# A change to a kernel

A Trainium2 kernel in Tile. Each change is traced through the code before it is run; then its result is given, and at the end why.

## The inputs

From the reference program:

~~~python
kernel_name = 'mk_conv_seq_d2_conv_nchw64_a5f704'
~~~

The reference program's inputs, by name, type and shape:

~~~text
x: float32 [8, 64, 64, 64]
L0_conv_wq: float32 [64, 64]
L0_conv_bq: float32 [64]
L0_conv_wk: float32 [64, 64]
L0_conv_bk: float32 [64]
L0_conv_wv: float32 [64, 64]
L0_conv_bv: float32 [64]
L1_conv_move1: float32 [1, 64, 1, 1]
L1_conv_w1: float32 [64, 64, 1, 1]
L1_conv_cb1: float32 [64]
L1_conv_gamma1: float32 [64]
L1_conv_beta1: float32 [64]
L1_conv_rm1: float32 [64]
L1_conv_rv1: float32 [64]
L1_conv_move3: float32 [1, 64, 1, 1]
L1_conv_w3: float32 [64, 64, 3, 3]
L1_conv_cb3: float32 [64]
L1_conv_gamma3: float32 [64]
L1_conv_beta3: float32 [64]
L1_conv_rm3: float32 [64]
L1_conv_rv3: float32 [64]
L1_conv_move5: float32 [1, 64, 1, 1]
L1_conv_w5: float32 [64, 64, 5, 5]
L1_conv_cb5: float32 [64]
L1_conv_gamma5: float32 [64]
L1_conv_beta5: float32 [64]
L1_conv_rm5: float32 [64]
L1_conv_rv5: float32 [64]
L1_conv_gw: float32 [64, 16]
L1_conv_gb: float32 [64]
~~~

## The kernel

This version passes the check below. Parts that the changes do not touch are left out, as marked.

~~~python
from contextlib import ExitStack
import concourse.bass as bass
import concourse.tile as tile
from concourse import mybir
from concourse._compat import with_exitstack
from concourse.masks import make_identity
F32 = mybir.dt.float32
BF16 = mybir.dt.bfloat16
I32 = mybir.dt.int32
AF = mybir.ActivationFunctionType
ALU = mybir.AluOpType
AX = mybir.AxisListType
PSUM = bass.MemoryType.PSUM
P = 128
C = 64
HH = 64
N = HH * HH
KS = (1, 3, 5)
QB = 512
NQ = N // QB
NK = N // P
ROWS = QB // HH
SPLIT = [slice(0, 224), slice(224, QB)]
H = C
# ... lines 25 to 31 left out
def conv_seq_kernel(ctx, tc, x, wqv, wk, wv, w1, w3, w5, wtap, gw, out):
# ... lines 33 to 35 left out
    of = out.rearrange("b c h w -> (b c) (h w)")
    img = [slice(0, C), slice(C, P)]
    cp = ctx.enter_context(tc.tile_pool(name="const", bufs=1))
# ... lines 39 to 41 left out
    fp = ctx.enter_context(tc.tile_pool(name="fp", bufs=1))
    sm = ctx.enter_context(tc.tile_pool(name="small", bufs=2))
    dp = ctx.enter_context(tc.tile_pool(name="dram", bufs=2, space=bass.MemoryType.DRAM))
    ps_s = ctx.enter_context(tc.tile_pool(name="ps_s", bufs=2, space=PSUM))
    ps_a = ctx.enter_context(tc.tile_pool(name="ps_a", bufs=1, space=PSUM))
    ps_m = ctx.enter_context(tc.tile_pool(name="ps_m", bufs=2, space=PSUM))
    def m_tile(name):
        return ps_m.tile([P, QB], F32, tag="m", name=name)
    def x_tile(name):
        return xp.tile([P, N], F32, tag="x", name=f"x_{name}")
    def load_x(name, rows, queues=(nc.sync,)):
        xt = x_tile(name)
        for c in range(4):
            cols = bass.ts(c, N // 4)
# ... lines 56 to 82 left out
    ones = cp.tile([P, P], F32, tag="ones", name="ones")
    nc.vector.memset(ones, 1.0)
    ident = cp.tile([P, P], F32, tag="ident", name="ident")
    make_identity(nc, ident)
# ... lines 87 to 112 left out
    bv2 = cp.tile([P, 1], F32, tag="bv2", name="bv2")
    ngb = cp.tile([P, 1], F32, tag="ngb", name="ngb")
    inv = cp.tile([P, 3], F32, tag="inv", name="inv")
    def warm(n):
        t = m_tile("warm")
        for _ in range(n):
            nc.tensor.matmul(t[:, 0:P], ones, ones, start=True, stop=True)
    def projection():
        t = m_tile("mm_p")
        nc.tensor.matmul(t[:, 0:P], wq_s, wk_s, start=True, stop=True)
        nc.vector.tensor_copy(mm, t[:, 0:P])
    def key_bias():
        t = m_tile("kb_p")
        nc.tensor.matmul(t[:, 0:1], wk_s, bq_s, start=True, stop=True)
        nc.vector.tensor_copy(kb, t[:, 0:1])
    def vectors():
        nc.vector.tensor_scalar(inv, rv, BN_EPS, None, ALU.add)
        nc.vector.tensor_scalar(bv2, bv_s, 2.0, None, ALU.mult)
        nc.vector.tensor_scalar(ngb, gb_s, -1.0, None, ALU.mult)
        nc.scalar.activation(inv, inv, AF.Sqrt)
        nc.scalar.activation(lim[:, 2:3], ones[:, 0:1], AF.Exp)
    sf = cp.tile([P, 3], F32, tag="sf", name="sf")
    nm = cp.tile([P, 3], F32, tag="nm", name="nm")
    def weight_mean(n):
        one = slice(n, n + 1)
        nc.vector.tensor_reduce(nm[:, one], w_all[:, taps[n]], AX.X, ALU.add, negate=True)
        nc.vector.tensor_scalar(nm[:, one], nm[:, one], 1.0 / (C * KS[n] ** 2), None, ALU.mult)
    def weight_scale(n):
        one = slice(n, n + 1)
        nc.vector.tensor_reduce(
            sf[:, one], w_all[:, taps[n]], AX.X, ALU.add, apply_absolute_value=True
        )
        nc.vector.tensor_scalar(sf[:, one], sf[:, one], 1.0 / (C * KS[n] ** 2), None, ALU.mult)
# ... lines 146 to 149 left out
    def norms():
        nc.vector.reciprocal(inv, inv)
        nc.vector.tensor_tensor(inv, inv, gamma, ALU.mult)
        nc.vector.tensor_tensor(scale, inv, sf, ALU.mult)
        for i, (n, f) in enumerate(((1, 1 / 24), (2, 1 / 360), (2, 1 / 45))):
            nc.vector.tensor_scalar(frac[:, i : i + 1], scale[:, n : n + 1], f, None, ALU.mult)
        nc.vector.tensor_tensor(sh3, cb, rm, ALU.subtract)
        nc.vector.tensor_tensor(sh3, sh3, inv, ALU.mult)
        nc.vector.tensor_tensor(sh3, sh3, beta, ALU.add)
        nc.vector.tensor_reduce(shift, sh3, AX.X, ALU.add)
    diag = cp.tile([C, 3, C], F32, tag="diag", name="diag")
    nmb = cp.tile([P, 3, C], F32, tag="nmb", name="nmb")
    def mean_rows():
        for n in range(3):
            nc.vector.tensor_scalar(diag[:, n, :], ident[0:C, 0:C], nm[0:C, n : n + 1], None, ALU.mult)
    def mean_rows_out():
        pm = m_tile("nmb_p")
        nc.tensor.matmul(
            pm[:, 0 : 3 * C], ones[0:C, :], diag.rearrange("p n c -> p (n c)"), start=True, stop=True
        )
        nc.vector.tensor_copy(nmb, pm[:, 0 : 3 * C].rearrange("p (n c) -> p n c", c=C))
    def centre(n):
        ws = w_tap[:, FIRST[n] : FIRST[n + 1], :]
        nc.vector.tensor_tensor(
            ws, ws, nmb[:, n : n + 1, :].broadcast_to([P, len(TAPS[n]), C]), ALU.add
        )
    def weight_signs(n):
        nc.scalar.activation(
            wt[:, FIRST[n] : FIRST[n + 1], :], w_tap[:, FIRST[n] : FIRST[n + 1], :], AF.Sign
        )
    def tap_row(k, r):
        at = FIRST[k // 2] + k * r
        return wt[:, at : at + k, :].rearrange("p k c -> p (k c)")
    def weight_combinations(k):
        tt, ts, stt = nc.vector.tensor_tensor, nc.vector.tensor_scalar, nc.vector.scalar_tensor_tensor
        w, g = wc[k], [tap_row(k, r) for r in range(k)]
        e, o = (w[:, k + 1 + i, :] for i in range(2))
        def ones_():
            tt(e, g[0], g[2], ALU.add)
            if k == 5:
                tt(e, e, g[4], ALU.add)
                tt(o, g[1], g[3], ALU.add)
            tt(w[:, 0, :], e, o if k == 5 else g[1], ALU.add)
            tt(w[:, 1, :], e, o if k == 5 else g[1], ALU.subtract)
            if k == 5:
                ts(w[:, 0:2, :], w[:, 0:2, :], 5.0, None, ALU.mult)
        def twos(i, g):
            stt(e, g[k - 1], 4.0, g[k - 3], ALU.mult, ALU.add)
            if k == 5:
                stt(e, e, 4.0, g[0], ALU.mult, ALU.add)
                stt(o, g[3], 4.0, g[1], ALU.mult, ALU.add)
            for f in (2.0, -2.0):
                stt(w[:, i, :], o if k == 5 else g[1], f, e, ALU.mult, ALU.add)
                i += 1
        def ends():
            ts(e, g[0], 15.0 if k == 5 else 1.0, None, ALU.mult)
            ts(o, g[k - 1], -15.0 if k == 5 else 4.0, None, ALU.mult)
        steps = [ones_, lambda: twos(2, g)]
        if k == 5:
            steps.append(lambda: twos(4, g[::-1]))
        return steps + [ends]
    class Pair:
        def __init__(self, name, xt):
            self.name, self.x = name, xt
            self.xs = sm.tile([P, 8], F32, tag="xs", name=f"xs_{name}")
            self.q, self.x2, self.s, self.y1, self.acc, self.o = {}, {}, {}, {}, {}, {}
            self.sides = []
            self.es, self.r, self.joint, self.sc, self.gap, self.t = {}, {}, None, None, None, None
        def tile(self, pool, tag, i, shape=(P, QB), dtype=F32):
            return pool.tile(list(shape), dtype, tag=tag, name=f"{tag}_{self.name}_{i}")
        def mean_part(self, c, cols, scalar=False):
            if scalar:
                junk = sm.tile([P, N // 4], BF16, tag="cl", name=f"mean_{self.name}_{c}")
                nc.scalar.activation(
                    junk[:, 0 : cols.stop - cols.start],
                    self.x[:, cols],
                    AF.Identity,
                    accum_out=self.xs[:, c : c + 1],
                )
            else:
                nc.vector.tensor_reduce(self.xs[:, c : c + 1], self.x[:, cols], AX.X, ALU.add)
        def mean_sum(self, parts=4):
            self.xm = self.tile(sm, "xm", 0, (P, 1))
            nc.vector.tensor_reduce(self.xm, self.xs[:, 0:parts], AX.X, ALU.add)
        def mean_scores(self):
            self.pm = m_tile(f"pm_{self.name}")
            for b in range(2):
                nc.tensor.matmul(
                    self.pm[img[b], 0:1], mm[img[b], img[b]], self.xm[img[b]], start=True, stop=True
                )
# ... lines 240 to 245 stand in the diff
            self.v = self.tile(xp, "v", 0, (P, NK, P))
            wx = self.wx = self.tile(sm, "wx", 0, (P, C + 2))
            for b in range(2):
                nc.vector.tensor_copy(wx[img[b], 0:C], wv_s[img[b], img[b]])
# ... lines 250 to 255 stand in the diff
            nc.vector.tensor_copy(q[img[0]], self.pq[0][img[0]])
            nc.scalar.copy(q[img[1]], self.pq[1][img[1]])
        def early_values(self):
            pv = self.pv = acc_banks(f"pv_{self.name}_e")
            for i in range(4):
                for h in range(2):
                    for b in range(2):
                        nc.tensor.matmul(
                            pv[b][img[h], i * C : (i + 1) * C],
                            self.x[img[b], bass.ds(i * P + h * H, H)],
                            self.wx[img[b], 0:C],
                            start=True,
                            stop=True,
                        )
        def early_values_out(self):
            for b in range(2):
# ... lines 272 to 294 stand in the diff
            for b in range(2):
                nc.scalar.activation(
                    e[:, b, :], ps[:, b, :], AF.Exp, scale=1.0 / 8.0, bias=self.add[:, b, j, 1:2]
                )
            return e
        def early_unary(self):
            self.eu = self.tile(sm, "eu", 0, (P, 2, NK))
            nc.scalar.activation(self.eu[:, :, 0:4], self.add[:, :, :, 0], AF.Exp)
        def mean_to_queries(self, qb):
            q = self.q[qb]
            nc.vector.tensor_scalar(q, q, self.mx, None, ALU.subtract)
        def values(self, g, unary=True):
            pv = ps_s.tile([P, 2, QB], F32, tag="s", name=f"pv_{self.name}_{g}")
            w = C + 1
            for i in range(4):
                for h in range(2):
                    for b in range(2):
                        nc.tensor.matmul(
                            pv[img[h], b, i * w : (i + 1) * w],
                            self.x[img[b], bass.ds((4 * g + i) * P + h * H, H)],
                            self.wx[img[b], 0:w],
                            start=True,
                            stop=True,
                        )
            pvv = pv[:, :, 0 : 4 * w].rearrange("p b (t c) -> p b t c", c=w)
            nc.scalar.copy(
                self.v[:, 4 * g : 4 * g + 4, :].rearrange("p t (b c) -> p b t c", b=2),
                pvv[:, :, :, 0:C],
            )
            if unary:
                if g == 0:
                    self.eu = self.tile(sm, "eu", 0, (P, 2, NK))
                nc.scalar.activation(
                    self.eu[:, :, 4 * g : 4 * g + 4], pvv[:, :, :, C], AF.Exp
                )
        def unary_part(self, g):
            t = self.tile(sm, "cl", g)
            tv = t.rearrange("p (t b c) -> p b t c", b=2, c=C)
            nc.vector.tensor_tensor(
                tv,
                self.v[:, 4 * g : 4 * g + 4, :].rearrange("p t (b c) -> p b t c", b=2),
                self.eu[:, :, 4 * g : 4 * g + 4].unsqueeze(3).broadcast_to([P, 2, 4, C]),
                ALU.mult,
            )
            if g == 0:
                self.vu = t
            else:
                if g == 1:
                    old, self.vu = self.vu, self.tile(fp, "vu", 0)
                else:
                    old = self.vu
                nc.vector.tensor_tensor(self.vu, old, t, ALU.add)
        def unary_sum(self):
            for w in (2 * P, P):
# ... lines 349 to 369 stand in the diff
            for b in range(2):
                nc.vector.tensor_scalar(wu[img[b], img[b]], ones[img[b], 0:C], u[img[b]], None, ALU.mult)
            us = self.tile(sm, "us", 0, (P, NQ))
            ux = self.tile(sm, "ux", 0, (P, NQ))
            um = self.tile(sm, "um", 0, (P, NQ))
            def logits(nb, again):
                pu = m_tile(f"pu_{self.name}_{nb}_{again}")
                nc.tensor.matmul(pu, wu, self.x[:, bass.ts(nb, QB)], start=True, stop=True)
                return pu
            for nb in range(NQ):
                nc.vector.tensor_reduce(um[:, nb : nb + 1], logits(nb, 0), AX.X, ALU.max)
            top = self.tile(sm, "top", 0, (P, 1))
            nc.vector.tensor_reduce(top, um, AX.X, ALU.max, negate=True)
            for nb in range(NQ):
                one = slice(nb, nb + 1)
                eu = self.tile(sm, "cl", f"e{nb}")
                nc.scalar.activation(eu, logits(nb, 1), AF.Exp, bias=top, accum_out=us[:, one])
                nc.vector.scalar_tensor_tensor(
                    eu, eu, 1.0, self.x[:, bass.ts(nb, QB)], ALU.mult, ALU.mult, accum_out=ux[:, one]
                )
            su = self.tile(sm, "su", 1, (P, 1))
            xu = self.tile(sm, "xu", 0, (P, 1))
            nc.vector.tensor_reduce(su, us, AX.X, ALU.add)
            nc.vector.tensor_reduce(xu, ux, AX.X, ALU.add)
            nc.vector.reciprocal(su, su)
            nc.vector.tensor_tensor(xu, xu, su, ALU.mult)
            po = m_tile(f"pw_{self.name}")
            nc.tensor.matmul(po[:, 0:1], wv_s, xu, start=True, stop=True)
            self.ou = self.tile(sm, "ou", 0, (P, 1))
            nc.vector.tensor_tensor(self.ou, po[:, 0:1], bv2, ALU.add)
        def check(self, r, i, sides=(0, 1)):
            w = r.shape[-1]
            for side in sides:
                if w <= 8:
                    junk = self.tile(sm, "ck", f"{i}_{side}", (P, 8), BF16)
                else:
                    junk = self.tile(fp, "rc", f"ck_{i}_{side}", dtype=BF16)
                nc.scalar.activation(
                    junk[:, 0:w],
                    r,
                    AF.Sign,
                    bias=lim[:, side : side + 1],
                    scale=1.0 - 2.0 * side,
                    accum_out=fit[:, side, i : i + 1],
                )
        def query_tiles(self, qb, two=None):
            self.pq = (two or misc_banks)(f"pq_{self.name}_{qb}")
        def queries(self, qb, b):
            nc.tensor.matmul(
                self.pq[b][img[b], :],
                mm[img[b], img[b]],
                self.x[img[b], bass.ts(qb, QB)],
                start=True,
                stop=True,
            )
        def queries_out(self, qb):
            q = self.q[qb] = self.tile(sm, "q", qb)
            nc.vector.tensor_scalar(q[img[0]], self.pq[0][img[0]], self.mx[img[0]], None, ALU.subtract)
            nc.scalar.activation(q[img[1]], self.pq[1][img[1]], AF.Identity, bias=self.nmx[img[1]])
        def copy_x(self, qb, row):
            self.xc = self.tile(fp, "xc", qb, (P, SPLIT[1].stop - SPLIT[1].start))
            for b in range(2):
                c = SPLIT[1 - b]
                nc.sync.dma_start(
                    out=self.xc[img[1 - b], 0 : c.stop - c.start],
                    in_=xf[row + b * C : row + b * C + C, qb * QB + c.start : qb * QB + c.stop],
                )
        def split_queries(self, qb, b, h):
            c = SPLIT[h]
            w = c.stop - c.start
            data = self.x[img[b], bass.ts(qb, QB)][:, c] if h == b else self.xc[img[h], 0:w]
            nc.tensor.matmul(
                self.pq[h][img[b], 0:w], mm[img[h], img[h]], data, start=True, stop=True
            )
        def split_queries_out(self, qb):
            q = self.q[qb] = self.tile(sm, "q", qb)
            data = [self.pq[h][:, 0 : c.stop - c.start] for h, c in enumerate(SPLIT)]
            nc.vector.tensor_scalar(q[:, SPLIT[0]], data[0], self.mx, None, ALU.subtract)
            nc.scalar.activation(q[:, SPLIT[1]], data[1], AF.Identity, bias=self.nmx)
        def scores(self, qb, j, neg=None, part=(slice(0, QB), 1), exp=True):
# ... lines 450 to 453 left out
            for i in range(n):
                for h in range(2):
                    for b in range(2):
                        nc.tensor.matmul(
                            ps[img[h], b, i * w : (i + 1) * w],
                            self.x[img[b], bass.ds((n * j + i) * P + h * H, H)],
# ... lines 460 to 465 left out
            if neg is not None:
                for b in range(2):
                    nc.tensor.matmul(ps[:, b, :], ones[img[b], :], neg[img[b], :], start=False, stop=True)
# ... lines 469 to 487 left out
        def summed(self, qb, j, e, dram=False):
# ... lines 489 to 492 left out
            elif j == 1:
                self.es[qb] = self.tile(sm, "es", qb, (P, 2, QB))[:, :, 0 : e.shape[-1]]
# ... lines 495 to 503 left out
        def add_in_dram(self, qb, e, first=False):
# ... lines 505 to 529 left out
        def fold_last(self, qb):
            t = self.parts[:, 0, :]
            nc.vector.tensor_reduce(
                rec, t.rearrange("p (k i) -> p k i", i=32), AX.X, ALU.add
            )
            nc.vector.reciprocal(rec, rec)
# ... lines 536 to 545 left out
        def sums_wide(self, qb, part=(slice(0, QB), 1)):
            cols, n = part
            w = cols.stop - cols.start
            sums = m_tile(f"su_{self.name}_{qb}_{cols.start}")
            es = self.es.pop(qb)
            for i in range(n):
                for b in range(2):
                    nc.tensor.matmul(
                        sums[img[b], 0:w],
                        ones[:, 0:C],
# ... lines 556 to 560 left out
        def reciprocals_wide(self, qb, cols):
            if cols.start == 0:
                self.r[qb] = self.tile(fp, "r", qb)
            for a in range(cols.start, cols.stop, P):
                c = slice(a, min(a + P, cols.stop))
                sums, at = self.sums_p
                nc.vector.reciprocal(self.r[qb][:, c], sums[:, c.start - at : c.stop - at])
# ... lines 568 to 572 left out
        def finish(self, qb, cols=slice(0, QB)):
            x2 = self.x2[qb][:, cols]
            nc.vector.tensor_tensor(x2, x2, self.r[qb][:, cols], ALU.mult)
            nc.vector.scalar_tensor_tensor(
                x2, x2, self.ou, self.x[:, bass.ts(qb, QB)][:, cols], ALU.add, ALU.add
# ... lines 578 to 580 left out
        def join_blocks(self):
            y = [self.tile(sm, "cl", f"j{p}", (P, 2 * QB), BF16) for p in (P, C)]
            self.joint = y, self.tile(sm, "es", "j", (P, 2 * QB))
            for i in range(2):
                cols = bass.ts(i, QB)
                self.y1[NQ - 2 + i] = [t[:, cols] for t in y]
                self.s[NQ - 2 + i] = self.joint[1][:, cols]
        def signs(self, qb, r0=0, r1=ROWS, copy=nc.sync.dma_start):
            if qb not in self.y1:
                self.y1[qb] = [
                    sm.tile([p, QB], BF16, tag=f"y{p}", bufs=4, name=f"y{p}_{self.name}_{qb}")
# ... lines 592 to 620 left out
        def combine(self, k, y, d, f, t):
# ... lines 622 to 631 left out
            def plus_minus(i, a, by, b):
                for r in range(2):
# ... lines 634 to 636 left out
                    else:
                        stt(out, a, by, b, ALU.mult, op)
            if k == 5:
                d, d4 = d
                def differences():
                    tt(d, y[:, 0:10, :], y[:, 2:12, :], ALU.subtract)
                    nc.vector.tensor_scalar(d4, d, 4.0, None, ALU.mult)
# ... lines 644 to 647 left out
                def second():
                    stt(f[:, 2], pairs(y, 3), -9.0, f[:, 2], ALU.mult, ALU.add)
                    tt(f[:, 3], pairs(d4, 0), pairs(d4, 4), ALU.add)
                def third():
                    stt(ends(f), pairs(d, 2), -17.0, f[:, 3], ALU.mult, ALU.add)
                    plus_minus(0, one(2, 1), None, one(2, 0))
                def fourth():
                    for r in range(2):
                        stt(
                            t[:, 4 + 2 * r : 6 + 2 * r, :], one(0, 0), 2.0 - 4.0 * r, one(0, 1), ALU.mult, ALU.add
# ... lines 658 to 660 left out
            def differences():
                tt(d[:, 0:8, :], y[:, 0:8, :], y[:, 2:10, :], ALU.subtract)
                stt(f[:, 0], pairs(y, 1), -4.0, pairs(y, 3), ALU.mult, ALU.add)
                plus_minus(0, one(0, 1), None, one(0, 0))
            def last():
                a = pairs(d, 1)
                for r in range(2):
                    stt(
                        t[:, 4 + 2 * r : 6 + 2 * r, :], a[:, :, 0:w], 4.0 * r - 2.0, a[:, :, w:], ALU.mult, ALU.subtract
                    )
                stt(ends(f), pairs(d, 0), 4.0, pairs(d, 2), ALU.mult, ALU.subtract)
# ... lines 672 to 720 left out
        def gap_column(self):
            if self.gap is None:
                self.gap, self.n_gaps = self.tile(sm, "gap", 0, (P, 2 * NQ)), 0
# ... lines 724 to 728 left out
        def hold(self, z, i, n, by, vector=False):
# ... lines 730 to 734 left out
            if vector:
                nc.vector.tensor_scalar(out, z, frac[:, by : by + 1], None, ALU.mult)
            else:
                nc.scalar.activation(out, z, AF.Identity, scale=frac[:, by : by + 1])
        def join(self, z, i, n):
            out = self.t[:, i : i + n, :].rearrange("p n w -> p (n w)")
            nc.vector.scalar_tensor_tensor(out, z, frac[:, 1:2], out, ALU.mult, ALU.add)
# ... lines 742 to 751 left out
        def end_products(self, qb):
            sv = self.s[qb].rearrange("p (q r) -> p q r", q=2)
            for n, at in ((6, 0), (7, 3 * HH)):
                out = sv[:, :, at : at + HH]
                nc.vector.scalar_tensor_tensor(
                    out, self.t[:, n, :].rearrange("p (q w) -> p q w", w=HH), 6.0, out, ALU.mult, ALU.add
                )
            self.t = None
        def add_pair(self, qb, n):
            sv = self.s[qb].rearrange("p (q i r) -> p q i r", q=2, i=2)
            x = self.pairs[:, n].rearrange("p q i w -> p q (i w)")
            for i, by in enumerate(((-4.0, -4.0), (1.0, 4.0), (1.0, 0.25))[n]):
                gap = dict(accum_out=self.gap_column()) if n == 2 else {}
                out = sv[:, :, i, :]
                nc.vector.scalar_tensor_tensor(out, x, by, out, ALU.mult, ALU.add, **gap)
        def rows(self, qb):
            return qb * ROWS, ROWS, self.y1[qb]
        def joint_rows(self, r0, r1):
            y = [t[:, r0 * HH : r1 * HH] for t in self.joint[0]]
            return N // HH - 2 * ROWS + r0, r1 - r0, y
        def conv_tap(self, rows, z, b, h, n, i, first, last):
# ... lines 773 to 775 left out
            else:
                r, c = TAPS[n][i]
                src = sy[n][0] if h == b else (self.sc3, self.sc)[n - 1]
                data = src[img[h], bass.ds(r0 + r, nr), c : c + HH]
# ... lines 780 to 786 left out
        def convs_out(self, rows, z, n, late=False):
# ... lines 788 to 800 left out
            for h in range(len(z[n])):
                gap = dict(accum_out=self.gap_column()) if n == 2 and (late or h == 1) else {}
                if late and (n, h) == (2, 0):
                    side = self.tile(fp, ("vu", "xc")[len(self.sides)], "late", (P, w))
# ... lines 805 to 808 left out
                else:
                    nc.vector.scalar_tensor_tensor(
                        s, z[n][h][:, 0:w], scale[:, n : n + 1], s, ALU.mult, ALU.add, **gap
# ... lines 812 to 815 left out
        def gate_mean(self):
            self.ga = self.tile(sm, "ga", 0, (P, 1))
            self.n_mean = self.n_gaps
            nc.vector.tensor_reduce(self.ga, self.gap[:, 0 : self.n_gaps], AX.X, ALU.add)
        def gate_logits(self):
            self.pg = m_tile(f"pg_{self.name}")
# ... lines 822 to 834 left out
        def gate_out(self):
            self.gt = self.tile(sm, "gt", 0, (P, 1))
            nc.scalar.activation(self.gt, self.pg[:, 0:1], AF.Exp, bias=ngb, scale=-1.0 / N)
            nc.vector.tensor_scalar(self.gt, self.gt, 1.0, None, ALU.add)
            nc.vector.reciprocal(self.gt, self.gt)
        def store(self, qb, rows, parts=1):
            s, x2, w = self.s.pop(qb), self.x2.pop(qb), QB // parts
            for i in range(parts):
                c = bass.ts(i, w)
                nc.vector.scalar_tensor_tensor(s[:, c], s[:, c], self.gt, x2[:, c], ALU.mult, ALU.add)
# ... lines 845 to 871 left out
        for at in range(max(len(seq) for seq in seqs.values())):
# ... lines 873 to 893 left out
    def mix_rows(q, c):
# ... lines 895 to 917 left out
        for _, h, b, (n, i, _) in order:
            if n == ("q",):
                q[0].split_queries(q[1], b, h)
            elif n == (1,):
                if left[n] == 2:
                    p.z1 = m_tile(f"z{p.name}_{qb}_1")
                p.conv_tap((r0, ROWS, y), [[p.z1]], b, 0, 0, 0, True, True)
            else:
                if banks5 is None:
                    banks5 = score_banks(f"z{p.name}_{qb}_5")
                if n[0] == 3:
                    if acc is None:
                        acc = acc_banks(f"z{p.name}_{qb}_3")
                    z = acc[n[1] // 4][:, bass.ts(n[1] % 4, 2 * HH)]
                elif n[1] in (4, 5):
                    z = banks5[0][:, bass.ts(n[1] - 4, 2 * HH)]
                elif n[1] < 4:
                    z = banks5[1][:, bass.ts(n[1], 2 * HH)]
                else:
                    if ends is None:
                        ends = m_tile(f"z{p.name}_{qb}_5e")
                    z = ends[:, bass.ts(n[1] - 6, 2 * HH)]
                p.row_product(z, b, *n, i)
            left[n] -= 1
            if left[n] > 0:
                continue
            if n == ("q",):
                q[0].split_queries_out(q[1])
            elif n == (3, 5):
                p.hold(acc[1][:, 0 : 4 * HH], 6, 2, 0, True)
            elif n == (5, 3):
                p.hold(banks5[0][:, 0 : 4 * HH], 4, 2, 2)
            elif n == (3, 3):
                p.hold(acc[0], 0, 4, 0)
        if c is not None:
            p.join(ends[:, 0 : 4 * HH], 6, 2)
            p.join(banks5[1], 0, 4)
    def one_bank(name):
        return [m_tile(name)]
    def banks(pool, tag):
        def two(name):
            t = pool.tile([P, 2, QB], F32, tag=tag, name=name)
            return [t[:, 0, :], t[:, 1, :]]
        return two
    quarters = [slice(c * N // 4, (c + 1) * N // 4) for c in range(4)]
    score_banks = banks(ps_s, "s")
    def score_tiles(name):
        return [ps_s.tile([P, 2, QB], F32, tag="s", name=f"{name}_{h}")[:, 0, :] for h in range(2)]
    def acc_banks(name):
        return [ps_a.tile([P, QB], F32, tag=f"acc{h}", name=f"{name}_{h}") for h in range(2)]
    def misc_banks(name):
        return [m_tile(f"{name}_{h}") for h in range(2)]
    def rows_of(pr):
        return slice(pr * P, (pr + 1) * P)
    def attend(pairs, early):
        pending = None
        n_blocks = n_pairs * NQ
        def block(g):
            return pairs[g // NQ], g % NQ
        def rows(g):
            return pairs[g // NQ], pairs[g // NQ].rows(g % NQ)
        def plan(g):
            at = {}
            def put(i, f, *a):
                at.setdefault(i, []).append((f, a))
            pr, qb = divmod(g, NQ)
            def nx():
                return pairs[pr + 1]
            if g >= 1:
                p, b = block(g - 1)
                put(0, p.weighted_out, b)
                put(0, p.send, b)
                put(0, p.gather, b)
            def both():
                q = block(g + 1) if g + 1 < n_blocks else None
                mix_rows(q, rows(g - 3) if g >= 3 else None)
            if g >= 1:
                put(0, both)
# ... lines 996 to 1001 stand in the diff
                put(1 if pr else 3, pairs[g // NQ].unary_out)
            if g == 1:
                put(5, mean_rows_out)
            if g >= 3:
                p3, b3 = block(g - 3)
                put(1, p3.begin_rows, b3)
                put(2, p3.sums_of_pairs)
                put(3, p3.odd_powers)
                put(3, p3.end_products, b3)
                put(4, p3.add_pair, b3, 0)
                put(8, p3.add_pair, b3, 1)
                put(9, p3.add_pair, b3, 2)
            if g >= 1:
                put(5, p.fold_first, b)
                put(6, p.fold, b)
                put(7, p.fold_last, b)
                put(8, p.spread, b)
                put(9, p.check_block, b, 0)
                put(11, p.check_block, b, 1)
                at0 = 13 if g < n_blocks - 1 else 11
                put(at0, p.added, b)
                put(at0 + 2, p.finish, b)
                put(at0 + (3 if g < n_blocks - 1 else 4), p.signs_wide, b, 2)
                put(at0 + (5 if g < n_blocks - 1 else 6), p.signs_wide, b, 1)
                put(at0 + 7, p.signs, b)
            if g + 2 < n_blocks:
                put(2, lambda: block(g + 2)[0].copy_x(block(g + 2)[1], (g + 2) // NQ * P))
            if 2 <= g < n_blocks - 1:
                p2, b2 = block(g - 2)
                for i in range(5):
                    put(18 + i, p2.row_step, b2, 5, i)
                put(22, p2.row_copies, 5)
                for i in range(2):
                    put(23 + i, p2.row_step, b2, 3, i)
                put(24, p2.row_copies, 3)
            if g == n_blocks - 4:
                put(14, p.copy_tile)
            if qb == 2 and pr >= 1:
                put(11, pairs[pr - 1].gate_mean)
                put(13, pairs[pr - 1].gate)
            if qb in (2, 3) and pr >= 1:
                for i in range(NQ // 2):
                    put((15, 12)[qb - 2] + 4 * i, pairs[pr - 1].store, NQ // 2 * (qb - 2) + i, rows_of(pr - 1))
            if g == 0:
                for i in range(NQ):
                    if i > 0:
                        put(4 * i - 1, pairs[0].values, i)
                    put(4 * i + 1, pairs[0].unary_part, i)
                put(31, pairs[0].unary_sum)
                for i, n in enumerate((2, 1, 0)):
                    put(8 + 8 * i, weight_mean, n)
                    put(12 + 8 * i, weight_scale, n)
                put(28, mean_rows)
            if g == 1:
                for i, n in enumerate((2, 1, 0)):
                    put(7 + 3 * i, centre, n)
                    put(8 + 3 * i, weight_signs, n)
                for i, f in enumerate(weight_combinations(5) + weight_combinations(3)):
                    put(17 + 2 * i, f)
            if g == 2:
                put(10, norms)
            if pr + 1 < n_pairs:
                if qb == 2:
                    def begin():
                        pairs[pr + 1] = Pair(str(pr + 1), x_tile(str(pr + 1)))
                    def load(cols):
                        nc.sync.dma_start(out=nx().x[:, cols], in_=xf[rows_of(pr + 1), cols])
                    put(1, begin)
                    for c in range(8):
                        put(9 + 2 * c, load, bass.ts(c, N // 8))
                if qb == 3:
                    for c in range(8):
                        cols = slice(c * QB, (c + 1) * QB)
                        put(14 + 2 * c, lambda c=c, cols=cols: nx().mean_part(c, cols, True))
                    put(30, lambda: nx().mean_sum(8))
                if qb >= 4:
                    for h in range(2):
                        i = 2 * (qb - 4) + h
                        put(14 + 8 * h, lambda i=i: nx().values(i))
                        put(17 + 8 * h, lambda i=i: nx().unary_part(i))
                    if qb == NQ - 1:
                        put(28, lambda: nx().unary_sum())
            if g == n_blocks - 1:
                put(1, pairs[-1].join_blocks)
            return at
        def plan_last():
            at, (first, _) = {}, PARTS
            for i, steps in plan(n_blocks - 1).items():
                at[i * QB // first[0].stop] = steps
            def put(i, f, *a):
                at.setdefault(i, []).append((f, a))
            p, b = pairs[-1], NQ - 1
            cols = first[0]
            r1 = cols.stop // HH
            put(NK - 5, lambda: mix(None, rows(n_blocks - 3), one_bank, score_banks))
            put(NK - 2, lambda: mix(None, (p, p.joint_rows(0, 6)), one_bank, score_banks))
            put(NK, p.weighted_out, b, cols)
            put(NK + 1, p.added, b, cols)
            put(NK + 1, p.sums_wide, b, first)
            put(NK + 1, p.reciprocals_wide, b, cols)
            put(NK + 2, p.finish, b, cols)
            put(NK + 3, lambda: p.check(p.r[b][:, cols], n_blocks - 1))
            put(NK + 4, p.signs_wide, b, 2, 0, r1)
            put(NK + 5, p.signs_wide, b, 1, 0, r1)
            put(NK + 6, p.signs, b, 0, r1)
            return at
        for g in range(n_blocks):
            pr, qb = divmod(g, NQ)
            last = g == n_blocks - 1
            at = plan_last() if last else plan(g)
            p = pairs[pr]
            parts = PARTS if last else ((slice(0, QB), 1),)
            steps = [(part, j) for part in parts for j in range(NK // part[1])]
            for i, (part, j) in enumerate(steps):
                first = g == 0 and j < len(early)
                e = early[j] if first else p.scores(qb, j, None, part)
                new = (p, (qb, j, e), part)
                if pending is not None:
                    pending[0].weighted(*pending[1], pending[2])
                    pending[0].summed(*pending[1], g < n_blocks - 1)
                for f, a in at.pop(i, ()):
                    f(*a)
                pending = new
            assert not at, at.keys()
        pending[0].weighted(*pending[1], pending[2])
        pending[0].summed(*pending[1])
        p, b = pairs[-1], NQ - 1
        part = PARTS[1]
        cols = part[0]
        r0, r1 = cols.start // HH, ROWS
        p.weighted_out(b, cols)
        p.sums_wide(b, part)
        p.added(b, cols)
        p.reciprocals_wide(b, cols)
        p.check(p.r[b][:, cols], n_pairs * (NQ + 1), (0,))
        p.finish(b, cols)
        for n in (2, 1):
            p.signs_wide(b, n, r0, r1, None)
            p.copy_signs(b, n, r0, r1, (nc.vector.tensor_copy, nc.gpsimd.tensor_copy))
        p.signs(b, r0, r1, nc.gpsimd.tensor_copy)
        def acc_bank(h):
            return lambda name: [ps_a.tile([P, QB], F32, tag=f"acc{h}", name=name)]
        def count(side):
            p.check(p.r[b][:, cols], n_pairs * (NQ + 1), (side,))
        mix(None, (p, p.joint_rows(6, 12)), acc_bank(0), score_banks, True)
        p.gate_mean()
        mix(None, (p, p.joint_rows(12, 16)), acc_bank(1), score_banks, True, [(count, 1)])
        p.gate_logits()
# ... lines 1150 to 1155 stand in the diff
        p.gate_out()
        p.sides_in()
# ... lines 1158 to 1165 stand in the diff
            nc.scalar.dma_start(out=of[rows_p, bass.ts(i, QB)], in_=p.s[i])
        p.store(2, rows_p, parts=2)
        good = sm.tile([P, 1], I32, tag="good", name="good")
        nc.vector.tensor_copy(good, pb[:, 0:1])
        for i in range(3, NQ):
            p.store(i, rows_p)
        return good
    with tc.manual_schedule():
        first = Pair("0", xt)
        warm(6)
        projection()
        vectors()
        key_bias()
        warm(6)
        first.mean_part(0, quarters[0])
        first.query_tiles(0, score_tiles)
        for b in range(2):
            first.queries(0, b)
        first.early_queries(0)
        early = [first.scores(0, j, exp=False) for j in range(2)]
        first.mean_part(1, quarters[1], True)
        first.mean_part(2, quarters[2])
        for c in range(2):
            first.mean_part(3 + c, slice(N * (6 + c) // 8, N * (7 + c) // 8), c == 1)
        first.value_tiles()
        first.early_values()
        load_weights()
        first.mean_sum(5)
        first.mean_scores()
        first.mean_scores_out()
# ... lines 1196 to 1205 stand in the diff
    with tc.If(n_good < P):
        neg = fp.tile([P, QB], F32, tag="t5", name="neg")
        nc.vector.memset(neg, 0.0)
        with tc.For_i(0, n_pairs * P, P) as row:
            rows = bass.ds(row, P)
            p = Pair("g", load_x("g", rows))
            for c in range(4):
                p.mean_part(c, quarters[c])
# ... lines 1214 to 1219 stand in the diff
                p.values(g, unary=False)
            for qb in range(NQ):
                mix((p, qb), None)
                for h in range(QB // P):
                    part = sm.tile([P, 2, NQ], F32, tag="part", name=f"part_{qb}_{h}")
                    for kb_ in range(NQ):
                        ps = ps_s.tile([P, 2, QB], F32, tag="s", name=f"px_{qb}_{h}_{kb_}")
                        for b in range(2):
                            nc.tensor.matmul(
                                ps[:, b, :],
                                p.q[qb][img[b], bass.ts(h, P)],
                                p.x[img[b], bass.ts(kb_, QB)],
                                start=True,
                                stop=True,
                            )
                        nc.vector.tensor_reduce(part[:, :, kb_], ps, AX.X, ALU.max)
                    nm = sm.tile([P, 2], F32, tag="nmx", name=f"nmx_{qb}_{h}")
                    nc.vector.tensor_reduce(nm, part, AX.X, ALU.max, negate=True)
                    pn = m_tile(f"pn_{qb}_{h}")
                    for b in range(2):
                        nc.tensor.matmul(
                            pn[C * b : C * b + 1, 0:P], nm[:, b : b + 1], ident, start=True, stop=True
                        )
                        nc.vector.tensor_copy(
                            neg[C * b : C * b + 1, bass.ts(h, P)], pn[C * b : C * b + 1, 0:P]
                        )
                for j in range(NK):
                    e = p.scores(qb, j, neg)
                    p.weighted(qb, j, e)
                    p.summed(qb, j, e)
                p.weighted_out(qb)
                p.sums_wide(qb)
                p.reciprocals_wide(qb, slice(0, QB))
                p.added(qb)
                p.finish(qb)
            p.copy_tile()
            for qb in range(NQ):
                for n in (1, 2):
                    p.signs_wide(qb, n)
            for qb in range(NQ):
                p.signs(qb)
                mix(None, (p, p.rows(qb)), acc_banks, score_banks)
            p.gate_mean()
            p.gate()
            for qb in range(NQ):
                p.store(qb, rows)
def kernel(**inputs):
    import numpy as np
    import concourse.bacc as bacc
    from concourse.bass_utils import run_bass_kernel_spmd
    def twice(w):
        a, b = w.shape
        z = np.zeros((2 * a, 2 * b), w.dtype)
        z[:a, :b] = w
        z[a:, b:] = w
        return z
    def conv(name):
        return np.asarray(inputs["L1_conv_" + name])
    lin = {n: np.asarray(inputs["L0_conv_" + n]) for n in ("wq", "wk", "wv", "bq", "bv")}
    groups = 4
    cg = C // groups
    order = np.arange(C).reshape(cg, groups).T.reshape(C)
    gw, gb = conv("gw"), conv("gb")
    gate_w = np.zeros((C, C), gw.dtype)
    for new, old in enumerate(order):
        g = old // cg
        gate_w[g * cg : (g + 1) * cg, new] = gw[old]
    cols = [conv(f"{n}{k}").reshape(C) for n in ("move", "cb", "gamma", "beta", "rm", "rv") for k in KS]
    cols += [lin["bq"], lin["bv"], gb[order]]
    vecs = np.stack(cols, axis=1)
    wtap = np.concatenate(
        [conv(f"w{k}").transpose(1, 2, 3, 0).reshape(C, k * k, C) for k in KS], axis=1
    )
    arrays = {
        "x": np.asarray(inputs["x"]),
# ... lines 1295 to 1314 left out
~~~

## The check

Each version is built for the chip and then run in the instruction-level simulator with its race detector on. The run must end, and the outputs must be finite and agree with the reference within bounds. A version can fail by a data race, a semaphore race, a deadlock, NaN or inf, wrong values, a read of memory that it has not written, or a refusal by the build. The simulator fills memory that was never written with NaN and refuses most reads of bytes that still belong to an earlier tile. Tile gives a tile its slot at its first write; tiles of one tag take their slots in the order in which the code first writes them, while other ready work may be reordered; a deadlock over slots is found when the kernel is built. The race detector takes semaphore waits and drains, with what follows from them, as order. Queue order serves between TensorE's matmuls and transposes, except in the row-tile case below; on another engine it does not order a compute instruction's write after an earlier compute instruction's read, whatever the distance. It also counts as data races, when nothing orders them, two engines on one PSUM bank and 32-partition quadrant, reads included; two matmuls from different row tiles of one tiling mode into one bank and quadrant; and two Pool instructions in which different Q7 cores both read or both write the same 16 partitions, the cores being counted from each operand's start partition. A wait on an engine's compute instruction covers its earlier compute instructions. Most reads of SBUF or PSUM bytes last written under another tensor's name are refused, padding included.

## Change 1, to the kernel above

~~~diff
--- before.py
+++ after.py
@@ -240,6 +240,7 @@
         def mean_scores_out(self):
             self.mx = self.tile(sm, "mx", 0, (P, 1))
             nc.vector.tensor_scalar(self.mx, self.pm[:, 0:1], 1.0 / N, None, ALU.mult)
+        def minus_mean_scores(self):
             self.nmx = self.tile(sm, "nmx", 0, (P, 1))
             nc.vector.tensor_scalar(self.nmx, self.pm[:, 0:1], -1.0 / N, None, ALU.mult)
         def value_tiles(self):
@@ -250,6 +251,10 @@
         def value_weights(self, tiles=True):
             if tiles:
                 self.value_tiles()
+            else:
+                nc.vector.tensor_scalar(
+                    self.wx[:, C + 1 : C + 2], self.pm[:, 0:1], -1.0 / (8 * N), None, ALU.mult
+                )
             nc.vector.tensor_tensor(self.wx[:, C : C + 1], self.mx, kb, ALU.add)
         def early_queries(self, qb):
             q = self.q[qb] = self.tile(sm, "q", qb)
@@ -272,23 +277,23 @@
                 nc.scalar.copy(
                     self.v[:, 0:4, img[b]], self.pv[b][:, 0 : 4 * C].rearrange("p (t c) -> p t c", c=C)
                 )
-        def early_columns(self):
-            nc.vector.tensor_scalar(self.wx[:, C + 1 : C + 2], self.nmx, 1.0 / 8.0, None, ALU.mult)
-            pb = misc_banks(f"pb_{self.name}_e")
-            for i in range(4):
+        def early_columns(self, i0):
+            if i0 == 0:
+                self.add = self.tile(sm, "add", 0, (P, 2, 4, 2))
+            pb = misc_banks(f"pb_{self.name}_e{i0}")
+            for i in range(2):
                 for h in range(2):
                     for b in range(2):
                         nc.tensor.matmul(
                             pb[b][img[h], 2 * i : 2 * i + 2],
-                            self.x[img[b], bass.ds(i * P + h * H, H)],
+                            self.x[img[b], bass.ds((i0 + i) * P + h * H, H)],
                             self.wx[img[b], C : C + 2],
                             start=True,
                             stop=True,
                         )
-            self.add = self.tile(sm, "add", 0, (P, 2, 4, 2))
             for b in range(2):
                 nc.vector.tensor_copy(
-                    self.add[:, b], pb[b][:, 0:8].rearrange("p (t c) -> p t c", c=2)
+                    self.add[:, b, i0 : i0 + 2], pb[b][:, 0:4].rearrange("p (t c) -> p t c", c=2)
                 )
         def early_exponentials(self, ps, j):
             e = ep.tile([P, 2, QB], F32, tag="e", name=f"e_{self.name}_e{j}")
@@ -349,21 +354,21 @@
                 nc.vector.tensor_tensor(
                     self.vu[:, 0:w], self.vu[:, 0:w], self.vu[:, w : 2 * w], ALU.add
                 )
-            su = self.tile(sm, "su2", 0, (P, 2))
-            nc.vector.tensor_reduce(su, self.eu, AX.X, ALU.add)
-            self.eub = self.tile(sm, "cl", "s")[:, 0:P]
+            nc.vector.tensor_reduce(self.vu[:, P : P + 2], self.eu, AX.X, ALU.add)
+        def unary_end(self):
+            self.po = m_tile(f"po_{self.name}")
+            nc.tensor.matmul(self.po[:, 0 : P + 2], ones, self.vu[:, 0 : P + 2], start=True, stop=True)
+        def unary_out(self):
+            po = self.po
+            su, raw = (self.tile(sm, n, 0, (P, 1)) for n in ("su", "raw"))
             for b in range(2):
-                nc.vector.tensor_scalar(self.eub[:, img[b]], ones[:, 0:C], su[:, b : b + 1], None, ALU.mult)
-        def unary_end(self):
-            po = self.po = m_tile(f"po_{self.name}")
-            nc.tensor.matmul(po[:, 0:1], self.vu[:, 0:P], ones[:, 0:1], start=True, stop=True)
-            nc.tensor.matmul(po[:, 1:2], self.eub, ones[:, 0:1], start=True, stop=True)
-        def unary_out(self):
-            su = self.tile(sm, "su", 0, (P, 1))
-            nc.vector.reciprocal(su, self.po[:, 1:2])
+                nc.vector.reciprocal(su[img[b]], po[img[b], P + b : P + b + 1])
             self.check(su, n_pairs * NQ + int(self.name))
+            nc.vector.scalar_tensor_tensor(
+                self.tile(sm, "cl", "o")[:, 0:P], po[:, 0:P], 1.0, ident, ALU.mult, ALU.mult, accum_out=raw
+            )
             self.ou = self.tile(sm, "ou", 0, (P, 1))
-            nc.vector.scalar_tensor_tensor(self.ou, self.po[:, 0:1], su, bv2, ALU.mult, ALU.add)
+            nc.vector.scalar_tensor_tensor(self.ou, raw, su, bv2, ALU.mult, ALU.add)
         def shifted_unary(self):
             u = self.tile(sm, "u", 0, (P, 1))
             nc.vector.tensor_tensor(u, self.mx, kb, ALU.add)
@@ -996,6 +1001,7 @@
             if qb == 4 and pr + 1 < n_pairs:
                 put(1, lambda: nx().mean_scores())
                 put(1, lambda: nx().mean_scores_out())
+                put(1, lambda: nx().minus_mean_scores())
                 put(2, lambda: nx().value_weights())
             if qb == 0 and pr >= 1 or g == 1:
                 put(1 if pr else 3, pairs[g // NQ].unary_end)
@@ -1150,6 +1156,8 @@
         nb_ = sm.tile([P, 1], F32, tag="nb", name="nb")
         nc.vector.tensor_reduce(nb_, fit, AX.XY, ALU.add)
         nc.vector.tensor_scalar(nb_, nb_, n_pairs * (16.0 * NQ + 2.0) - 16.0 + 2 * QB, None, ALU.is_equal)
+        pb = m_tile("pb")
+        nc.tensor.matmul(pb[:, 0:1], ones, nb_, start=True, stop=True)
         pre = acc_banks("pre")
         for i in range(2):
             nc.tensor.matmul(pre[i], ident, p.x2[i], start=True, stop=False)
@@ -1158,8 +1166,6 @@
         diag_g = sm.tile([P, P], F32, tag="diag_g", bufs=1, name="diag_g")
         nc.scalar.activation(diag_g, ident, AF.Identity, scale=p.gt)
         rows_p = rows_of(n_pairs - 1)
-        pb = m_tile("pb")
-        nc.tensor.matmul(pb[:, 0:1], ones, nb_, start=True, stop=True)
         for i in range(2):
             nc.tensor.matmul(pre[i], diag_g, p.s[i], start=False, stop=True)
             nc.scalar.copy(p.s[i], pre[i])
@@ -1196,10 +1202,12 @@
         warm(3)
         first.early_values_out()
         first.value_weights(False)
-        first.early_columns()
+        first.minus_mean_scores()
+        first.early_columns(0)
         early = [first.early_exponentials(ps, j) for j, ps in enumerate(early)]
+        first.mean_to_queries(0)
+        first.early_columns(2)
         first.early_unary()
-        first.mean_to_queries(0)
         mix((first, 1), None)
         good = attend([first] + [None] * (n_pairs - 1), early)
     n_good = nc.values_load(good[0:1, 0:1])
@@ -1214,6 +1222,7 @@
             p.mean_sum()
             p.mean_scores()
             p.mean_scores_out()
+            p.minus_mean_scores()
             p.value_weights()
             p.shifted_unary()
             for g in range(NQ):
~~~

### Trace

1. Hunks, in order.
- a: `minus_mean_scores` takes over the `nmx` write; it reads `pm[:, 0:1]` (PSUM tag "m", bufs=2).
- b: `value_weights(False)` writes `wx[:, 65:66]` from `pm` with factor -1/(8N).
- c: `early_columns(i0)`: two calls, two key tiles each, a new `misc_banks` pair per call, `add` [P,2,4,2] filled in halves.
- d: `unary_sum` reduces `eu` into `vu[:, 128:130]`; `unary_end` is one matmul of 130 columns; `unary_out` takes per-image reciprocals and a diagonal sum into the new tag "raw", with a junk tile of tag "cl".
- e: `minus_mean_scores` at step 1 of qb == 4.
- f, g: the `pb` tile and its matmul move ahead of `pre` and `gate_out`.
- h: prologue order changes.
- i: `minus_mean_scores` in the `If` branch.

2. Hunks a, b, h: does `pm` still own its slot at the two later reads? Prologue "m" tiles: `mean_scores` writes `pm` (slot s), `warm(3)` writes "warm" (slot 1-s). Then `value_weights(False)` and `minus_mean_scores` read `pm`. Only after that does `early_columns(0)` write `pb_e0_0` and `pb_e0_1`. One takes the slot of "warm", which has no reader. The other waits for the release of `pm`. Those matmuls already need `wx[:, 64:66]`. The `nmx` read is a VectorE instruction that needs `pm` alone, so the release cannot depend on `pb`. No cycle forms. The hunk begins at `warm(3)`, directly after `mean_scores_out()` at line 1195, so no third "m" tile comes between.

3. Hunk b, value: before, `nmx / 8` = `pm * (-1/N) / 8`. Now `pm * (-1/(8N))` with N = 4096, a power of two, so the result is identical. The operand is one PSUM input on VectorE with fp32 out to SBUF. `wx` is [P, 66], so column 65 is in range, and it is written before `early_columns(0)` reads `wx[img[b], 64:66]`.

4. Hunk c by hand. i0=0, i=0: x columns 0..63 (h=0) and 64..127 (h=1) go to `pb[b][img[h], 0:2]`. i=1: columns 128..255 go to 2:4. i0=2: i=0 takes 256..383, i=1 takes 384..511. The copy reads `pb[b][:, 0:4]`, all written on both partition halves, as [P,2,2] into `add[:, b, i0:i0+2]`, also [P,2,2]. Row tile b keeps its own tile `pb[b]`, so two row tiles do not meet in one bank within a call. Across calls, a slot is reused only after the copy that read it, and that copy waited on the earlier matmuls. All matmuls are `start=True, stop=True`, with no accumulation.

5. Hunk h: is `add` read before it is written? `early` holds j = 0, 1 (`for j in range(2)`), so `early_exponentials` reads `add[:, b, 0:2, 1:2]`, which `early_columns(0)` wrote. `early_unary` reads `add[:, :, :, 0]` over all four t, and it stands after `early_columns(2)`. `add` is allocated once, under `if i0 == 0`. Both readers are covered.

6. Hunk h, queue cycles. `early_columns(2)` needs both "m" slots, which the VectorE copies of call 0 free; those precede `mean_to_queries(0)` and the call-2 copies in the code. `mean_to_queries(0)` rewrites `q[0]` in place after the early score matmuls, which were traced earlier. It still comes after them and before any later `scores(0, j)`. `nmx` is first read by `split_queries_out` inside `mix((first, 1), None)`, after `minus_mean_scores`. The body of `mix` is left out.

7. Hunk d, `unary_sum`. The fold with w=256 gives `vu[:, 0:256] += vu[:, 256:512]`. With w=128 it gives `vu[:, 0:128] += vu[:, 128:256]`. The reduce then overwrites `vu[:, 128:130]`, which the second fold reads. Is that write ordered after the read? Queue order does not do it on VectorE. Both accesses are to the tile `vu`, in traced code with no hand-written semaphores, so Tile's write-after-read tracking places the wait. The kernel's other in-place chains, such as `nc.vector.tensor_tensor(self.vu, old, t, ALU.add)`, rest on the same tracking. Shapes: `eu` [P,2,32] reduced over X gives [P,2]. All 32 columns are written by then: 0:4 by `early_unary` or `values(0)`, the rest by `values(1..7)`.

8. Hunk d, `unary_end`. `po[m, c] = sum_p vu[p, c]` for every m, with c in 0..129. That is 520 bytes, inside one bank. The Trainium skill, "TensorE: Matmul & The Clock Gate", states that a matmul computes `lhsT.T @ rhs`; here K=128, M=128, N=130, all fp32. `vu` is the fp tile from g=1 on, with 512 columns written. Its last read is still `unary_end`, so the tag "vu" lives as long as before.

9. Hunk d, `unary_out`, values. The layout of `tv` is "p (t b c)", so folded column b*64+c is image b, channel c. The old `po[:, 0:1]` at partition m was `sum_p vu[p, m]`. The new `raw[m] = sum_c po[m, c] * 1.0 * ident[m, c] = po[m, m]`, the same sum. The old denominator at partition m in `img[b]` was `sum_p su[p, b]`. The new one is `po[img[b], 128+b]`, which matches. The two reciprocals fill partitions 0..63 and 64..127 of `su` before `check` reads all of it. `ou = raw * su + bv2` as before.

10. Operands and banks. The diagonal instruction has one PSUM tensor and one SBUF tensor; the Trainium skill, "PSUM — Partial Sum Buffer", allows VectorE at most one PSUM tensor input. The mult/mult form with `accum_out` also appears in `shifted_unary`. The final instruction has `raw`, `su` and `bv2` all starting at partition 0. All three readers of `po` are on VectorE, and `check` on ScalarE reads SBUF `su`, so no second engine reads the bank. "raw" adds two padded slots of a [P,1] tile, while "su2" goes.

11. Tag "cl" (bufs=2). The long-lived `eub` goes. The new tile "o" is written once and never read. At g=1 step 3, the last earlier "cl" tiles are the `unary_part` tiles, whose adds into `vu` precede it. For pair pr at qb=0 step 1 the same holds. The `join_blocks` tiles come at g = n_blocks-1, later than the last `unary_out` at qb=0. A slot is therefore free or freed by earlier work.

12. Hunks e, i. `minus_mean_scores` follows `mean_scores_out` at once in both places, which rebuilds the old sequence. `value_weights()` with tiles=True skips column 65, and `values` reads `wx[.., 0:65]` only.

13. Hunks f, g. "m" order at the tail: `pg` from `gate_logits`, then `pb`. Now `pb` is written before `gate_out` reads `pg`, so both are live: two tiles, two slots. The slot `pb` takes belongs to a tile older than `pg`, from the `mix` calls; the rest of `gate_logits` (lines 822 to 834) and `mix` are left out. The printed lines show only `pg` there. The matmul needs `nb_`, written on the line above, and `nb_` waits on ScalarE checks that were traced earlier. The `pre` groups sit in `ps_a` banks, so `start=True` on `pb` clears none of their bits. No printed "m" tile follows before `tensor_copy(good, pb[:, 0:1])`. The body of `sides_in` is left out.

14. Weighing. No step led to a failure. The riskiest new access is the overwrite of `vu[:, P : P + 2]` after the fold that reads those columns. It is ordered as a tracked write-after-read, and it stands after the `for w in (2 * P, P)` loop. Next come the later reads of `pm`, closed by `first.minus_mean_scores()` standing before `first.early_columns(0)`, and the earlier `pb` slot. The forecast is a pass.

Verdict before the run: it passes the check (chance of passing: 85 in 100).

### Result

The version passed the check. It also gave the right result on a Trainium2 chip.

## Why change 1 passed

A near version deadlocked:

~~~text
DeadlockException: Deadlock detected!
Tile pb_0_e0_1_239 (needed by I-241, InstMatmult from kernel.py::287) is waiting for a slot of tag 'm' of pool 'ps_m' (bufs=2); all of that tag's slots are held by pb_0_e0_0_238, pm_0_224.
If the tiles on a line above must be live at the same time, raise bufs= for their tag or give some of them another tag.
  line 1320, in kernel: with tile.TileContext(nc) as tc:
~~~

From that version to this one:

~~~diff
--- before.py
+++ after.py
@@ -1203,7 +1203,7 @@
         first.early_values_out()
         first.value_weights(False)
+        first.minus_mean_scores()
         first.early_columns(0)
         early = [first.early_exponentials(ps, j) for j, ps in enumerate(early)]
-        first.minus_mean_scores()
         first.mean_to_queries(0)
         first.early_columns(2)
~~~

The tightest place is the two-slot tag "m" in the prologue. Splitting off `minus_mean_scores` created a later read of `self.pm[:, 0:1]`, and `pm` keeps its slot until that read. `early_columns(0)` takes two "m" tiles through `misc_banks`, so with `bufs=2` it needs the slot of `pm` back. The line that keeps this right is `first.minus_mean_scores()` standing before `first.early_columns(0)`: both late readers of `pm` are traced first and need neither `pb` tile.

In the near version that call stood after `early_columns(0)`. The message names the result: `pb_0_e0_1_239` waits for a slot of 'm', held by `pb_0_e0_0_238` and `pm_0_224`. Three tiles were live against two slots. The `nmx` read was traced behind the VectorE copies into `self.add`, and the copy of `pb[1]` needs the missing slot; likely `tc.manual_schedule()` holds that order, which the message does not name. The first `pb` tile cannot be released either, since its i=0, h=1 matmul follows the stalled one.

The rule comes from the code and the message: live tiles of one tag may not exceed `bufs`. The deadlock was found at build, so that version gave no program. The passing order also ran correctly on the chip.

The trace in hindsight. Step 2 decided it: `pm` is released by reads traced before `early_columns(0)`, the same order the near version broke. One inference in it is false: a read that needs `pm` alone can still wait on `pb`, as the same read did in the near version; the order of the calls is what frees the slot. The key columns of step 4 and the 520 bytes of step 8 hold on a recount. Step 6 names `split_queries_out` as the first reader of `nmx` inside `mix`, but the printed code calls it only in `mix_rows`, and `queries_out` reads `nmx` too; either way the read follows `minus_mean_scores`. Step 13 gives the slot that `pb` takes to a tile of the `mix` calls; the body of `mix` is left out. Step 14 ranked the `vu[:, P : P + 2]` overwrite first and the `pm` lifetime second; the near run shows that the second can break. Step 7 leaned partly on other in-place chains in the passing code; steps 6 and 13 rested on left-out lines (`mix`, the rest of `gate_logits`, `sides_in`). The pass settles those for the check: no slot cycle at the earlier `pb`, and no race reported on `vu`.

To carry over. When a read of a PSUM tile is split off or moved later, list the tiles of that tag first written between its write and its last read, and count the live ones against `bufs`; a helper such as `misc_banks` takes two slots at once.
